# A change to a kernel

A Trainium2 kernel in Tile for eight cores. Each change is traced through the code before it is run; then its result is given, and at the end why.

## The inputs

From the reference program:

~~~python
kernel_name = 'mk_recurrent_d1_jaxref_r4_0cc78c'
_drawn_inputs = setup_float32
def setup_float32(seed: int=0):
    np.random.seed(seed)
    _w = jnp.asarray
    def _L0_attn_setup():
        import jax, jax.numpy as jnp
        import numpy as np
        B, S, D = (2, 512, 1024)
        NH, NKV = (32, 8)
        HD = D // NH
        NREP = NH // NKV
        SCALE = HD ** (-0.5)
        key = jax.random.key(0)
        kx, kq, kk, kv, ko = jax.random.split(key, 5)
        s = 0.02
        return {'x': jax.random.normal(kx, (B, S, D), dtype=jnp.float32), 'wq': jax.random.normal(kq, (D, NH * HD), dtype=jnp.float32) * s, 'wk': jax.random.normal(kk, (D, NKV * HD), dtype=jnp.float32) * s, 'wv': jax.random.normal(kv, (D, NKV * HD), dtype=jnp.float32) * s, 'wo': jax.random.normal(ko, (NH * HD, D), dtype=jnp.float32) * s}
    _L0_attn_in = _L0_attn_setup()
    def _L0_ffn_setup():
        import jax, jax.numpy as jnp
        import numpy as np
        B, S, D, O, E, R = (2, 1024, 1024, 1024, 8, 16)
        TOP_K = 2
        SCALING = 32.0 / 16.0
        key = jax.random.key(0)
        k = jax.random.split(key, 6)
        x = jax.random.normal(k[0], (B, S, D), dtype=jnp.float32)
        W_base = jax.random.normal(k[1], (O, D), dtype=jnp.float32) * 0.02
        b_base = jax.random.normal(k[2], (O,), dtype=jnp.float32) * 0.02
        W_router = jax.random.normal(k[3], (E, D), dtype=jnp.float32) * 0.01
        lora_A = jax.random.normal(k[4], (E, R, D), dtype=jnp.float32) * (1.0 / np.sqrt(D))
        lora_B = jax.random.normal(k[5], (E, O, R), dtype=jnp.float32) * 0.02
        return {'x': x, 'W_base': W_base, 'b_base': b_base, 'W_router': W_router, 'lora_A': lora_A, 'lora_B': lora_B}
    _L0_ffn_in = _L0_ffn_setup()
    _d = {'L0_attn_x': _L0_attn_in['x'], 'L0_attn_wq': _L0_attn_in['wq'], 'L0_attn_wk': _L0_attn_in['wk'], 'L0_attn_wv': _L0_attn_in['wv'], 'L0_attn_wo': _L0_attn_in['wo'], 'L0_ffn_W_base': _L0_ffn_in['W_base'], 'L0_ffn_b_base': _L0_ffn_in['b_base'], 'L0_ffn_W_router': _L0_ffn_in['W_router'], 'L0_ffn_lora_A': _L0_ffn_in['lora_A'], 'L0_ffn_lora_B': _L0_ffn_in['lora_B']}
    _x0 = _d['L0_attn_x']
    _d['L0_attn_x'] = jax.random.normal(jax.random.fold_in(jax.random.key(0), 1), (2, 2048, 1024), dtype=_x0.dtype)
    del _x0
    return _d
def setup_float32(seed=0):
    import zlib
    import numpy as np
    out = dict(_drawn_inputs(seed))
    spreads = {}
    factors = {'L0_attn_wq': 8.0,
     'L0_attn_wk': 8.0,
     'L0_attn_wv': 3.862,
     'L0_attn_wo': 3.914,
     'L0_ffn_W_base': 4.694,
     'L0_ffn_b_base': 25.433,
     'L0_ffn_W_router': 8.0,
     'L0_ffn_lora_A': 8.0,
     'L0_ffn_lora_B': 8.0}
    for name, (base, spread) in spreads.items():
        noise = np.random.default_rng([zlib.crc32(name.encode()), seed]).standard_normal(out[name].shape)
        drawn = base * np.exp(spread * noise) if base else spread * noise
        out[name] = jnp.asarray(drawn.astype(out[name].dtype))
    for name, factor in factors.items():
        out[name] = (out[name] * factor).astype(out[name].dtype)
    return out
def setup_inputs():
    return {k: jnp.asarray(v).astype(jnp.bfloat16) for k, v in setup_float32(0).items()}
~~~

## The kernel

This version passes the check below. Parts that the changes do not touch are left out, as marked.

~~~python
import concourse.bass as bass
import concourse.tile as tile
from concourse import mybir
BF = mybir.dt.bfloat16
F32 = mybir.dt.float32
U32 = mybir.dt.uint32
AF = mybir.ActivationFunctionType
ALU = mybir.AluOpType
AX = mybir.AxisListType
ALL = ("core_a", "core_b", "hbm")
GROUP = [list(range(8))]
SCALE = 32.0 ** -0.5
SHIFT = 70.0 / SCALE
NEG = -1.0e30
WARM = 8
def input_shard_spec():
    return {
        "L0_attn_wq": (None, ALL),
        "L0_attn_wk": (None, ALL),
        "L0_attn_wv": (None, ALL),
        "L0_ffn_W_base": (ALL, None),
        "L0_ffn_b_base": (ALL,),
        "L0_ffn_lora_B": (None, ALL, None),
    }
def kernel(tc, ins, outs):
    nc = tc.nc
    x = ins["L0_attn_x"].flatten_outer_dims() if hasattr(ins["L0_attn_x"], "flatten_outer_dims") else ins["L0_attn_x"][:, :, :].flatten_outer_dims()
    out = outs[0]
    pid = nc.sync.partition_id()
    row0 = pid * 128 + (pid // 4) * 1536
    from contextlib import ExitStack
    with ExitStack() as es:
        pool = lambda name, bufs: es.enter_context(tc.sbuf_pool(name=name, bufs=bufs))
        cst = pool("cst", 1)
        big = pool("big", 3)
        wk2 = pool("wk2", 2)
        ft = pool("ft", 5)
        sm = pool("sm", 2)
        ptp = pool("ptp", 6)
        ps_s = es.enter_context(tc.psum_pool(name="ps_s", bufs=2))
        ps_o = es.enter_context(tc.psum_pool(name="ps_o", bufs=1))
        ps_m = es.enter_context(tc.psum_pool(name="ps_m", bufs=2))
        def T(p, shape, dt, name, tag=None):
            return p.tile(shape, dt, name=name, tag=tag or name)
        E = mybir.EngineType
        prologue = ExitStack()
        prologue.enter_context(tc.manual_schedule(engines={E.PE, E.Activation, E.DVE, E.Pool, E.SP}))
        xo = [T(cst, [128, 1024], BF, f"xo{p}") for p in range(4)]
        def load_x(p):
            nc.sync.dma_start(out=xo[p][:], in_=x[bass.ds(row0 + p * 512, 128), :])
        load_x(0)
        load_x(1)
        wkv = T(cst, [128, 8, 64], BF, "wkv")
        nc.sync.dma_start(out=wkv[:, :, 0:32], in_=ins["L0_attn_wk"][:, :].rearrange("(k p) c -> p k c", p=128))
        nc.sync.dma_start(out=wkv[:, :, 32:64], in_=ins["L0_attn_wv"][:, :].rearrange("(k p) c -> p k c", p=128))
        wq = T(cst, [128, 8, 128], BF, "wq")
        nc.sync.dma_start(out=wq[:], in_=ins["L0_attn_wq"][:, :].rearrange("(k p) c -> p k c", p=128))
        load_x(2)
        wb_in = T(wk2, [128, 1024], BF, "wb_in", tag="yo")
        lb_in = T(cst, [128, 8, 16], BF, "lb_in")
        bcol = T(cst, [128, 1], BF, "bcol")
        la_in = T(wk2, [128, 1024], BF, "la_in", tag="yo")
        wr_in = T(ft, [8, 1024], BF, "wr_in", tag="f")
        def late_loads():
            nc.vector.tensor_copy(xo[3][:, 0:1], xall[0][:, 0, 8, 0:1])
            load_x(3)
            nc.sync.dma_start(out=wb_in[:], in_=ins["L0_ffn_W_base"][:, :])
            nc.sync.dma_start(out=lb_in[:], in_=ins["L0_ffn_lora_B"][:, :, :].rearrange("e o r -> o e r"))
            nc.sync.dma_start(out=bcol[:], in_=ins["L0_ffn_b_base"][:].rearrange("(o a) -> o a", a=1))
            nc.sync.dma_start(out=la_in[:], in_=ins["L0_ffn_lora_A"][:, :, :].flatten_outer_dims())
            nc.sync.dma_start(out=wr_in[:], in_=ins["L0_ffn_W_router"][:, :])
        wo = T(cst, [128, 8, 1024], BF, "wo")
        def const(shape, dt, name, fill, *sels, eng=None):
            t = T(cst, shape, dt, name)
            (eng or nc.gpsimd).memset(t[:], fill)
            for pattern, cmp, v, base, cm, rows in sels:
                nc.gpsimd.affine_select(out=t[rows, :], in_=t[rows, :], pattern=pattern, compare_op=cmp, fill=v, base=base, channel_multiplier=cm)
            return t
        def zeros(shape, name, eng):
            t = T(cst, shape, BF, name)
            fl = t[:]
            if len(shape) == 3:
                fl = fl.rearrange("p a b -> p (a b)")
            eng.memset(fl.bitcast(U32), 0)
            return t
        full = slice(0, 128)
        ident = const([128, 128], BF, "ident", 0.0, ([[-1, 128]], ALU.not_equal, 1.0, 0, 1, full))
        S9 = [zeros([128, 128], f"S9{p}", nc.vector) for p in range(4)]
        mhalf = const([128, 1], F32, "mhalf", -0.5, eng=nc.vector)
        onesq = const([128, 128], BF, "onesq", 1.0, eng=nc.vector)
        KT = [zeros([128, 4, 128], f"KT{b}", nc.vector) for b in range(2)]
        mbt = [zeros([128, 4, 128], f"mbt{b}", nc.vector) for b in range(2)]
        KA = [T(cst, [128, 2048], BF, f"KA{b}") for b in range(2)]
        for b in range(2):
            nc.gpsimd.memset(KA[b][:].bitcast(U32), 0x3F803F80)
        QA = [[None, None], [None, None]]
        QA[0][0] = zeros([128, 2048], "QA00", nc.gpsimd)
        V = [T(cst, [128, 16, 34], BF, f"V{b}") for b in range(2)]
        xT = [T(cst, [128, 9, 128], BF, f"xT{p}") for p in range(4)]
        RS = [T(cst, [128, 2], F32, f"RS{p}") for p in range(4)]
        VAL, VE, STT = {}, {}, {}
        def own_t(p):
            pt = T(ps_m, [128, 8, 128], BF, "ptr", tag="m")
            for k in range(8):
                nc.tensor.transpose(pt[:, k, :], xo[p][:, 128 * k:128 * k + 128], ident[:])
            nc.scalar.copy(xT[p][:, 0:8, :], pt[:])
        def stat_half(p, h):
            if h == 0:
                STT[p] = T(sm, [128, 2, 6], F32, "st")
            nc.vector.bn_stats(STT[p][:, h, :], xo[p][:, 512 * h:512 * h + 512])
        def stat_pow(p):
            mv = T(sm, [128, 2], F32, "mv")
            nc.vector.bn_aggr(mv[:], STT[p][:])
            vals = T(cst, [128, 3], F32, f"vals{p}")
            ve = T(cst, [128, 1], F32, f"ve{p}")
            nc.vector.tensor_scalar(ve[:], mv[:, 1:2], 1e-5, None, op0=ALU.add)
            nc.gpsimd.tensor_tensor(vals[:, 1:2], ve[:], mhalf[:], op=ALU.pow)
            nc.vector.tensor_copy(vals[:, 0:1], mv[:, 0:1])
            nc.vector.tensor_copy(S9[p][:, 6:7], vals[:, 0:1])
            VAL[p], VE[p] = vals, ve
        def stat_rows(p):
            vals, s9 = VAL[p], S9[p]
            nc.vector.tensor_tensor(vals[:, 2:3], VE[p][:], vals[:, 1:2], op=ALU.mult)
            nc.vector.tensor_copy(s9[:, 0:3], vals[:])
            nc.vector.tensor_tensor(s9[:, 3:6], vals[:], s9[:, 0:3], op=ALU.subtract)
            pt = T(ps_m, [128, 128], BF, "ptr1", tag="m")
            nc.tensor.transpose(pt[:], s9[:], ident[:])
            nc.vector.tensor_copy(xT[p][:, 8, :], pt[:])
        def stat_rs(p):
            nc.vector.tensor_copy(RS[p][:, 0:1], VAL[p][:, 1:2])
            nc.vector.tensor_scalar(RS[p][:, 1:2], VAL[p][:, 1:2], 0.5, None, op0=ALU.mult)
        def gather(dst, src, before=None, between=None):
            with tc.collective(replica_groups=GROUP, shared_outs=[dst[:]], sems=1) as cc:
                (s,) = cc.sems
                if before is not None:
                    before()
                inc = cc.remote_dma_broadcast_einops(dst[:].rearrange("p r k t -> p r (k t)"), src[:].rearrange("p k t -> p (k t)"), remote_sem=s, repeat="R p f -> S p R f")
                if between is not None:
                    between()
                cc.wait_inc(s, inc, acquire=[dst[:]])
        xall = [T(big, [128, 8, 9, 128], BF, f"xa{p}", tag="big") for p in range(3)]
        C = {}
        w9 = T(cst, [128, 192], BF, "w9")
        wbT = T(cst, [128, 10, 128], BF, "wbT")
        def sum_columns(src, n, name):
            o9 = T(cst, [n, 128], BF, name)
            nc.vector.memset(o9[:].bitcast(U32), 0)
            cs = T(sm, [n, 1], F32, name + "s")
            junk = T(ft, [128, 1024], BF, "junk", tag="f")
            nc.scalar.activation(junk[0:n, :], src, AF.Copy, scale=-1.0, accum_out=cs[:])
            nc.vector.tensor_copy(o9[:, 0:1], cs[:])
            nc.vector.tensor_copy(o9[:, 3:4], cs[:])
            nc.vector.tensor_tensor(o9[:, 6:7], cs[:], o9[:, 0:1], op=ALU.subtract)
            return o9
        def weight_sums():
            pc = T(ps_m, [128, 192], F32, "pc", tag="m")
            for k in range(8):
                nc.tensor.matmul(pc[:, 128:192], onesq[:], wkv[:, k, :], start=(k == 0), stop=(k == 7))
            for k in range(8):
                nc.tensor.matmul(pc[:, 0:128], onesq[:], wq[:, k, :], start=(k == 0), stop=(k == 7))
            chi = T(cst, [128, 192], BF, "chi")
            nc.vector.tensor_copy(chi[:], pc[:])
            clo = T(cst, [128, 192], F32, "clo")
            nc.vector.tensor_tensor(clo[:], pc[:], chi[:], op=ALU.subtract)
            nc.vector.tensor_scalar(clo[:], clo[:], C["cB"][:], None, op0=ALU.mult)
            nc.vector.scalar_tensor_tensor(w9[:], chi[:], C["cA"][:], clo[:], op0=ALU.mult, op1=ALU.add)
        def base_weights():
            pt = T(ps_m, [128, 8, 128], BF, "ptr", tag="m")
            for k in range(8):
                nc.tensor.transpose(pt[:, k, :], wb_in[:, 128 * k:128 * k + 128], ident[:])
            nc.scalar.copy(wbT[:, 0:8, :], pt[:])
            o9 = sum_columns(wb_in[:], 128, "wb9")
            nc.vector.tensor_copy(o9[:, 2:3], bcol[:])
            nc.vector.tensor_copy(o9[:, 5:6], bcol[:])
            pt = T(ps_m, [128, 2, 128], BF, "ptr2", tag="m")
            nc.tensor.transpose(pt[:, 0, :], lb_in[:].rearrange("o e r -> o (e r)"), ident[:])
            nc.tensor.transpose(pt[:, 1, :], o9[:], ident[:])
            nc.vector.tensor_copy(wbT[:, 8:10, :], pt[:])
        def before():
            own_t(0)
            stat_half(0, 0)
            stat_half(0, 1)
            stat_pow(0)
            stat_half(1, 0)
            stat_rows(0)
        def between():
            own_t(1)
            stat_half(1, 1)
            stat_pow(1)
            stat_half(2, 0)
            stat_half(2, 1)
            stat_pow(2)
            stat_rows(1)
            C["cA"] = const([128, 1], F32, "cA", 0.0, ([[0, 1]], ALU.not_equal, -1.0, 0, 1, full), ([[0, 1]], ALU.not_equal, -1.0, -3, 1, full))
            C["cB"] = const([128, 1], F32, "cB", 0.0, ([[0, 1]], ALU.not_equal, -1.0, -6, 1, full))
            C["sel"] = const([128, 128], BF, "sel", 0.0, ([[0, 128]], ALU.not_equal, 1.0, -1, 1, full), ([[0, 128]], ALU.not_equal, 1.0, -4, 1, full))
            weight_sums()
            QA[0][1] = zeros([128, 2048], "QA01", nc.gpsimd)
            C["cmask"] = const([128, 128], F32, "cmask", 0.0, ([[-1, 128]], ALU.is_ge, NEG, 0, 1, full))
            own_t(2)
            stat_rows(2)
            g0, g1 = slice(0, 64), slice(64, 128)
            C["MA"] = const([128, 128], BF, "MA", 1.0, *[([[1, 128]], ALU.is_ge, 0.0, -1, -2, g) for g in (g0, g1)])
            C["MB"] = const([128, 128], BF, "MB", -30000.0, *[([[-1, 128]], ALU.is_ge, 0.0, 0, 2, g) for g in (g0, g1)])
            C["dmask"] = const([128, 128], BF, "dmask", 3.0e38, ([[1, 128]], ALU.is_ge, 0.0, 0, -1, full))
            C["zero"] = const([128, 128], BF, "zero", 0.0)
            for b in range(2):
                nc.gpsimd.memset(V[b][:, :, 32:34], 2.0)
            warm = T(ps_m, [128, 512], F32, "warm", tag="m")
            for _ in range(WARM):
                nc.tensor.matmul(warm[:], ident[:], KA[0][:, 0:512], start=True, stop=True)
        def after():
            for pr in range(2):
                QA[1][pr] = zeros([128, 2048], f"QA1{pr}", nc.gpsimd)
            C["flag"] = const([128, 16], F32, "flag", 1.0)
            iota8 = T(cst, [128, 8], F32, "iota8")
            nc.gpsimd.iota(iota8[:], pattern=[[1, 8]], base=0, channel_multiplier=0, allow_small_or_imprecise_dtypes=True)
            C["iota8"] = iota8
        def last_piece():
            own_t(3)
            stat_half(3, 0)
            stat_half(3, 1)
            stat_pow(3)
            stat_rows(3)
            for p in range(4):
                stat_rs(p)
        gather(xall[0], xT[0], before, between)
        gather(xall[1], xT[1], None, after)
        sel, cA, cB, cmask, MA, MB, dmask, zero, flag, iota8 = (C[n] for n in ("sel", "cA", "cB", "cmask", "MA", "MB", "dmask", "zero", "flag", "iota8"))
        wball = T(cst, [128, 8, 10, 128], BF, "wball")
        laT = T(cst, [128, 9, 136], BF, "laT")
        def lora_weights():
            pt = T(ps_m, [128, 8, 128], BF, "ptr", tag="m")
            for k in range(8):
                nc.tensor.transpose(pt[:, k, :], la_in[:, 128 * k:128 * k + 128], ident[:])
            nc.vector.tensor_copy(laT[:, 0:8, 0:128], pt[:])
            la9 = sum_columns(la_in[:], 128, "la9")
            wr9 = sum_columns(wr_in[:], 8, "wr9")
            yield 2, 8, False
            pt = T(ps_m, [128, 8, 8], BF, "ptr8", tag="m")
            for k in range(8):
                nc.tensor.transpose(pt[:, k, :], wr_in[:, 128 * k:128 * k + 128], ident[0:8, 0:8])
            nc.vector.tensor_copy(laT[:, 0:8, 128:136], pt[:])
            yield 1, 4, False
            pt = T(ps_m, [128, 136], BF, "ptr3", tag="m")
            nc.tensor.transpose(pt[:, 0:128], la9[:], ident[:])
            nc.tensor.transpose(pt[:, 128:136], wr9[:], ident[0:8, 0:8])
            nc.vector.tensor_copy(laT[:, 8, :], pt[:])
            yield 1, 0, False
        PASS, LAT = 0.263, 0.22
        clk = {"pe": 0.0, "act": 0.0, "dve": 0.0}
        slots = [0.0, 0.0]
        INF = 1.0e9
        held = []
        deferred = []
        def pe(us):
            clk["pe"] += us
        def dve(us, after=None):
            t = max(clk["dve"], clk["pe"] + LAT if after is None else after) + us
            clk["dve"] = t
            return t
        def act(us, after=None):
            t = max(clk["act"], clk["pe"] + LAT if after is None else after) + us
            clk["act"] = t
            return t
        def take():
            i = min((0, 1), key=lambda j: slots[j])
            slots[i] = INF
            held.append(i)
        def free(t, which=0):
            slots[held.pop(which)] = t + LAT
        QS, RB, KVS, QT, MT, KVT = {}, {}, {}, {}, {}, {}
        def project_kv(p):
            xa = xall[p]
            c = slice(512 * p, 512 * p + 512)
            rb = [None, None]
            for b in range(2):
                yield 1, "small", GT[p]
                take()
                prs = T(ps_m, [128, 512], F32, "prs", tag="m")
                nc.tensor.matmul(prs[:], sel[:], xa[:, 4 * b:4 * b + 4, 8, :], start=True, stop=True)
                rb[b] = T(ft, [128, 512], F32, f"rb{b}", tag="f")
                if p == 0:
                    nc.scalar.copy(rb[b][:], prs[:])
                else:
                    nc.vector.tensor_copy(rb[b][:], prs[:])
                free(dve(0.6), -1)
                RB[b, p] = rb[b]
            yield 3, "acc", 0
            take()
            pkv = T(ps_m, [128, 512], F32, "pkv", tag="m")
            for k in range(9):
                for b in range(2):
                    nc.tensor.matmul(pkv[64 * b:64 * b + 64, :], wkv[:, k, :] if k < 8 else w9[:, 128:192], xa[:, 4 * b:4 * b + 4, k, :], start=(k == 0), stop=(k == 8))
                if k % 3 == 2 and k < 8:
                    yield 3, None, 0
            kvs = T(wk2, [128, 512], BF, "kvs")
            for b in range(2):
                r = slice(64 * b, 64 * b + 64)
                nc.vector.tensor_tensor(kvs[r, :], pkv[r, :], rb[b][r, :], op=ALU.mult)
            t = dve(1.2)
            free(t)
            for b in range(2):
                kr = slice(64 * b, 64 * b + 32)
                if p == 0:
                    for g in range(4):
                        nc.vector.tensor_copy(KT[b][32 * g:32 * g + 32, g, :], kvs[kr, 0:128])
                nc.vector.tensor_copy(KA[b][0:32, c], kvs[kr, :])
                nc.vector.tensor_copy(KA[b][64:96, c], kvs[kr, :])
            dve(0.8)
            KVS[p], KVT[p] = kvs, t
        def project_v(p):
            yield 1, "small", KVT[p]
            take()
            kvs = KVS[p]
            pv = T(ps_m, [128, 4, 4, 32], BF, "pvt", tag="m")
            for j in range(4):
                nc.tensor.transpose(pv[:, j, :, :].rearrange("t a d -> t (a d)"), kvs[:, 128 * j:128 * j + 128], ident[:])
            for bb in range(2):
                nc.vector.tensor_copy(V[bb][:, 4 * p:4 * p + 4, 0:32], pv[:, :, 2 * bb + 1, :])
            free(dve(0.3), -1)
        def project_q(p, b):
            xa = xall[p]
            c = slice(512 * p, 512 * p + 512)
            yield 3, "acc", 0
            take()
            pq = T(ps_m, [128, 512], F32, "pq", tag="m")
            for k in range(9):
                nc.tensor.matmul(pq[:], wq[:, k, :] if k < 8 else w9[:, 0:128], xa[:, 4 * b:4 * b + 4, k, :], start=(k == 0), stop=(k == 8))
                if k % 3 == 2 and k < 8:
                    yield 3, None, 0
            qs = T(wk2, [128, 512], BF, f"qs{b}")
            nc.vector.tensor_tensor(qs[:], pq[:], RB[b, p][:], op=ALU.mult)
            t = dve(0.6)
            free(t)
            for h in range(4):
                if p == 0:
                    nc.scalar.copy(QA[b][h // 2][64 * (h % 2):64 * (h % 2) + 32, c], qs[32 * h:32 * h + 32, :])
                else:
                    nc.vector.tensor_copy(QA[b][h // 2][64 * (h % 2):64 * (h % 2) + 32, c], qs[32 * h:32 * h + 32, :])
            dve(0.8)
            QS[b, p], QT[b, p] = qs, t + LAT
        def standin(p, b):
            qs = QS[b, p]
            c = slice(512 * p, 512 * p + 512)
            mx = T(sm, [128, 4, 4], F32, "mx")
            for i in range(4):
                yield 1, "small", QT[b, p]
                take()
                ps = T(ps_m, [128, 4, 128], F32, "psx", tag="m")
                nc.tensor.matmul(ps[:], qs[:, 128 * i:128 * i + 128], KT[b][:], start=True, stop=True)
                if p == 0 and i == 0:
                    tmp = T(ft, [128, 4, 128], F32, "tmpm", tag="f")
                    nc.vector.tensor_tensor(tmp[:], ps[:], cmask[:].rearrange("p (o q) -> p o q", o=1).to_broadcast([128, 4, 128]), op=ALU.add)
                    nc.vector.tensor_reduce(mx[:, i, :], tmp[:], axis=AX.X, op=ALU.max)
                    dve(0.6)
                else:
                    nc.vector.tensor_reduce(mx[:, i, :], ps[:], axis=AX.X, op=ALU.max)
                free(dve(0.6), -1)
            mb = mbt[b]
            nc.vector.tensor_scalar(mb[:].rearrange("p i (h z) -> p i h z", h=4)[:, :, :, 0], mx[:], SHIFT, -1.0, op0=ALU.add, op1=ALU.mult)
            t = dve(0.15) + LAT
            yield 1, "small", t
            take()
            pm = T(ps_m, [128, 512], BF, "pm", tag="m")
            for i in range(4):
                nc.tensor.transpose(pm[:, 128 * i:128 * i + 128], mb[:, i, :], ident[:])
            for h in range(4):
                r = 64 * (h % 2) + 32
                if p == 0 and h % 2:
                    nc.scalar.copy(QA[b][h // 2][r:r + 1, c], pm[32 * h:32 * h + 1, :])
                else:
                    nc.vector.tensor_copy(QA[b][h // 2][r:r + 1, c], pm[32 * h:32 * h + 1, :])
            t = dve(1.35)
            free(t, -1)
            MT[p, b] = t + LAT
        attT = {}
        acc = {}
        PT = {}
        def units_of(p, b):
            us = []
            for kb in range(4 * p):
                for pr in range(2):
                    us.append([(kb, pr, 0, 0)])
            d = 4 * p
            us += [[(d, pr, 0, 0)] for pr in range(2)]
            us += [[(d + 3, pr, 384, 0), (d + 1, pr, 128, 128)] for pr in range(2)]
            us += [[(d + 2, 0, 256, 0), (d + 2, 1, 256, 256)]]
            return us
        def scores(p, b, unit):
            pS = T(ps_s, [128, 2, 512], F32, "pS")
            P = T(ptp, [128, 2, 512], BF, "P")
# ... lines 393 to 410 left out
            def clamp():
                n = len(diag)
                st = diag[1] - diag[0] if n == 2 else 128
                v = P[:].rearrange("p g (c q) -> p g c q", q=st)[:, :, 0:n, 0:128]
                nc.vector.tensor_tensor(v, v, dmask[:].rearrange("p (a c q) -> p a c q", a=1, c=1).to_broadcast([128, 2, n, 128]), op=ALU.min)
            return clamp
        def values(p, b, unit):
# ... lines 418 to 425 left out
            for kb, pr, off, at in unit:
                for i in range(off // 128, 4):
                    for h in (2 * pr, 2 * pr + 1):
                        P, g, sh = PT[p, b, kb, h]
                        c = sh + 128 * i
                        nc.tensor.matmul(acc[i // 2][:, i % 2, h, :], P[:, g, c:c + 128], V[b][:, kb, 0:33], start=False, stop=(h == 3 and ((kb == d + 1 and i == 1) or (kb == d + 2 and i == 3))))
        AT = {}
        def normalise(p, b):
            rl = T(sm, [128, 4, 4, 1], F32, "rl")
            at = T(wk2, [128, 4, 4, 32], BF, "at")
            for i in range(2):
                sl = slice(2 * i, 2 * i + 2)
                nc.vector.reciprocal(rl[:, sl], acc[i][:, :, :, 32:33])
                nc.vector.tensor_tensor(at[:, sl], acc[i][:, :, :, 0:32], rl[:, sl].to_broadcast([128, 2, 4, 32]), op=ALU.mult)
            nc.vector.tensor_tensor(flag[:], flag[:], rl[:].rearrange("p a b c -> p (a b c)"), op=ALU.min)
            AT[p, b] = at
        def to_features(p, b, t):
            yield 1, "small", t
            take()
            at = AT[p, b]
            pa = T(ps_m, [128, 512], BF, "pa", tag="m")
            for i in range(4):
                nc.tensor.transpose(pa[:, 128 * i:128 * i + 128], at[:, i, :, :].rearrange("p h d -> p (h d)"), ident[:])
            nc.vector.tensor_copy(attT[p][:, b, :], pa[:])
            free(dve(0.35), -1)
            if b == 1:
                exchange(p)
                if p == 0:
                    xall.append(T(big, [128, 8, 9, 128], BF, "xa3", tag="big"))
                    gather(xall[3], xT[3])
                    GT[3] = clk["pe"] + 10.0
        G = [T(cst, [128, 1024], BF, f"G{p}") for p in range(4)]
        def gate(p, wait):
            yield 2.5, "small", wait
            take()
            pr_ = T(ps_m, [128, 136], F32, "prt", tag="m")
            for k in range(9):
                nc.tensor.matmul(pr_[:], xT[p][:, k, :], laT[:, k, :], start=(k == 0), stop=(k == 8))
            lg = T(sm, [128, 8], F32, "lg")
            nc.vector.tensor_scalar(lg[:], pr_[:, 128:136], RS[p][:, 0:1], None, op0=ALU.mult)
            m8 = T(sm, [128, 8], F32, "m8")
            i8 = T(sm, [128, 8], U32, "i8")
            nc.vector.max_with_indices(m8[:], i8[:], lg[:])
            d = T(sm, [128, 1], F32, "d")
            nc.vector.tensor_tensor(d[:], m8[:, 0:1], m8[:, 1:2], op=ALU.subtract)
            t = dve(0.6)
            fi = T(sm, [128, 2], F32, "fi")
            nc.vector.tensor_copy(fi[:], i8[:, 0:2])
            e1 = T(sm, [128, 8], F32, "e1")
            nc.vector.tensor_scalar(e1[:], iota8[:], fi[:, 0:1], None, op0=ALU.is_equal)
            e2 = T(sm, [128, 8], F32, "e2")
            nc.vector.tensor_scalar(e2[:], iota8[:], fi[:, 1:2], None, op0=ALU.is_equal)
            dve(0.3)
            th = T(sm, [128, 1], F32, "th")
            nc.scalar.activation(th[:], d[:], AF.Tanh, scale=0.5)
            yield 0, None, act(0.25, t) + LAT
            w1 = T(sm, [128, 2], F32, "w1")
            nc.vector.tensor_scalar(w1[:, 0:1], th[:], 1.0, None, op0=ALU.add)
            nc.vector.tensor_scalar(w1[:, 1:2], th[:], -1.0, 1.0, op0=ALU.mult, op1=ALU.add)
            nc.vector.tensor_scalar(e1[:], e1[:], w1[:, 0:1], None, op0=ALU.mult)
            wt = T(sm, [128, 8], F32, "wt")
            nc.vector.scalar_tensor_tensor(wt[:], e2[:], w1[:, 1:2], e1[:], op0=ALU.mult, op1=ALU.add)
            hw = T(sm, [128, 8, 16], BF, "hw")
            nc.vector.tensor_tensor(hw[:], pr_[:, 0:128].rearrange("p (e r) -> p e r", e=8), wt[:].rearrange("p (e o) -> p e o", o=1).to_broadcast([128, 8, 16]), op=ALU.mult)
            t = dve(0.5)
            free(t)
            yield 0.3, "small", t + LAT
            take()
            hT = T(sm, [128, 128], BF, "hT")
            pth = T(ps_m, [128, 128], BF, "pth", tag="m")
            nc.tensor.transpose(pth[:], hw[:].rearrange("p e r -> p (e r)"), ident[:])
            nc.vector.tensor_copy(hT[:], pth[:])
            th_ = dve(0.15) + LAT
            free(th_, -1)
            for n in range(2):
                yield 3, "acc", 0
                take()
                pf = T(ps_m, [128, 512], F32, "pf", tag="m")
                ws = wball[:, 4 * n:4 * n + 4]
                for k in range(8):
                    nc.tensor.matmul(pf[:], xT[p][:, k, :], ws[:, :, k, :], start=(k == 0), stop=False)
                    if k == 2:
                        yield 3, None, 0
                    if k == 5:
                        yield 4, None, th_
                nc.tensor.matmul(pf[:], xT[p][:, 8, :], ws[:, :, 9, :], start=False, stop=False)
                nc.tensor.matmul(pf[:], hT[:], ws[:, :, 8, :], start=False, stop=True)
                tt = T(ft, [128, 512], F32, "tt", tag="f")
                nc.scalar.activation(tt[:], pf[:], AF.Tanh, scale=RS[p][:, 1:2])
                yield 0, None, act(0.49) + LAT
                nc.vector.scalar_tensor_tensor(G[p][:, 512 * n:512 * n + 512], tt[:], 1.0, pf[:], op0=ALU.add, op1=ALU.mult)
                free(dve(0.6))
        AR = {}
        def exchange(p):
            ar = T(wk2, [128, 8, 128], BF, "ar")
            AR[p] = ar
            with tc.collective(replica_groups=GROUP, shared_outs=[ar[:]], sems=1) as cc:
                (s,) = cc.sems
                inc = cc.remote_dma_broadcast_einops(ar[:], attT[p][:].rearrange("p b (j t) -> p (b j) t", t=128), remote_sem=s, rearrange="R p S f -> S p R f")
                cc.wait_inc(s, inc, acquire=[ar[:]])
        def finish(p):
            ar = AR[p]
            yo = T(wk2, [128, 1024], BF, "yo")
            for n in range(2):
                sl = slice(512 * n, 512 * n + 512)
                yield 3, "acc", XT[p]
                take()
                pp = T(ps_m, [128, 512], F32, "pp", tag="m")
                for k in range(8):
                    nc.tensor.matmul(pp[:], ar[:, k, :], wo[:, k, sl], start=(k == 0), stop=(k == 7))
                    if k % 3 == 2:
                        yield (3 if k == 2 else 2), None, 0
                y = T(ft, [128, 512], F32, "y", tag="f")
                nc.vector.scalar_tensor_tensor(y[:], pp[:], RS[p][:, 0:1], G[p][:, sl], op0=ALU.mult, op1=ALU.mult)
                free(dve(0.6))
                nc.vector.tensor_tensor(yo[:, sl], y[:], xo[p][:, sl], op=ALU.add)
                dve(0.6)
            oa = T(big, [128, 8, 1024], BF, f"oa{p}", tag="big")
            with tc.collective(replica_groups=GROUP, shared_outs=[oa[:]], sems=1) as cc:
                (s,) = cc.sems
                inc = cc.remote_dma_broadcast_einops(oa[:], yo[:], remote_sem=s, repeat="R p f -> S p R f")
                cc.wait_inc(s, inc, acquire=[oa[:]])
            for b in range(2):
                nc.sync.dma_start(out=out[b, 512 * p:512 * p + 512, :].rearrange("(j t) o -> t j o", t=128), in_=oa[:, 4 * b:4 * b + 4, :])
        def load_wo():
            yield 0, None, 0
            nc.vector.tensor_copy(wo[:, 0, 0:1], QS[0, 1][:, 0:1])
            dve(0.07)
            nc.sync.dma_start(out=wo[:], in_=ins["L0_attn_wo"][:, :].rearrange("(k p) c -> p k c", p=128))
        def lora_weights():
            yield 2, "small", 0
            take()
            pt = T(ps_m, [128, 8, 128], BF, "ptr", tag="m")
            for k in range(8):
                nc.tensor.transpose(pt[:, k, :], la_in[:, 128 * k:128 * k + 128], ident[:])
            nc.vector.tensor_copy(laT[:, 0:8, 0:128], pt[:])
            free(dve(0.6), -1)
            yield 1, "small", 0
            take()
            pt = T(ps_m, [128, 8, 8], BF, "ptr8", tag="m")
            for k in range(8):
                nc.tensor.transpose(pt[:, k, :], wr_in[:, 128 * k:128 * k + 128], ident[0:8, 0:8])
            nc.vector.tensor_copy(laT[:, 0:8, 128:136], pt[:])
            free(dve(0.1), -1)
            yield 0, None, 0
            la9 = sum_columns(la_in[:], 128, "la9")
            act(1.0, 0)
            yield 0, None, 0
            wr9 = sum_columns(wr_in[:], 8, "wr9")
            t = act(1.0, 0)
            t = dve(0.5, t + LAT)
            yield 1, "small", t + LAT
            take()
            pt = T(ps_m, [128, 136], BF, "ptr3", tag="m")
            nc.tensor.transpose(pt[:, 0:128], la9[:], ident[:])
            nc.tensor.transpose(pt[:, 128:136], wr9[:], ident[0:8, 0:8])
            nc.vector.tensor_copy(laT[:, 8, :], pt[:])
            free(dve(0.15), -1)
        def run(*gens):
            for g in gens:
                for _ in g:
                    pass
        GT, XT = {0: 0.0, 1: 0.0, 2: 0.0, 3: INF}, {}
        run(project_kv(0), project_q(0, 0), standin(0, 0), project_v(0))
        late_loads()
        base_weights()
        last_piece()
        flag, iota8 = C["flag"], C["iota8"]
        prologue.close()
        es.enter_context(tc.manual_schedule(engines={E.PE, E.Activation, E.DVE}))
        gather(xall[2], xT[2])
        gather(wball, wbT)
        for k_ in clk:
            clk[k_] = 0.0
        slots[0] = slots[1] = 0.0
        held.clear()
        MT[0, 0] = 0.0
        GT[2] = 2.0
        wb_ready = 12.0
        units = [(p, b, u) for p in range(4) for b in range(2) for u in units_of(p, b)]
        N = len(units)
        start = {}
        for i, (p, b, u) in enumerate(units):
            start.setdefault((p, b), i)
        class Stream:
            def __init__(self):
                self.items = []
                self.cur = None
                self.next = None
            def add(self, when, make, need=None):
                self.items.append((when, make, need))
            def head(self, i):
                while self.cur is None and self.items:
                    when, make, need = self.items[0]
                    if i < when or (need is not None and not need()):
                        return None
                    self.items.pop(0)
                    self.cur = make()
                    self.next = next(self.cur, None)
                    if self.next is None:
                        self.cur = None
                return self.next if self.cur is not None else None
            def step(self):
                pe(self.next[0] * PASS)
                self.next = next(self.cur, None)
                if self.next is None:
                    self.cur = None
        ST = {n: Stream() for n in "NSAB"}
# ... lines 634 to 654 left out
        def run_clamps(force=None):
            while clamps and (clamps[0][1] <= clk["pe"] + 0.1 or (force is not None and clamps[0][0] <= force)):
                j, t, fn = clamps.pop(0)
                fn()
                pv_ready[j] = dve(0.33, t) + LAT
# ... lines 660 to 676 left out
        def scores_time():
# ... lines 678 to 686 left out
            if i >= 2:
                t = max(t, exp_done[i - 2], exp_done[i - 1] - 0.45)
            return t
        def do_pv():
# ... lines 691 to 695 left out
            if u[0][0] == 4 * p + 2:
                normalise(p, b)
                t = dve(1.1) + LAT
                state["norm"] = t
                ST["N"].add(0, lambda: to_features(p, b, t))
                XT[p] = t + 6.0
        def pv_time():
            if not pvq:
                return INF
            j = pvq[0]
            if j != state["i"] - 1 or True:
                t = pv_ready[j]
            p, b, u = units[j]
            if t >= INF:
                t = exp_done[j] + 0.7
            if u[0][0] == 0 and u[0][1] == 0:
                t = max(t, state["norm"])
            return t
        S = ST["S"]
        ST["A"].add(0, lambda: project_q(0, 1))
        S.add(0, lambda: standin(0, 1), lambda: (1, 0) in QS)
        for p in range(1, 4):
            w = start[p - 1, 0]
            ST["A"].add(w, lambda p=p: project_kv(p), lambda p=p: len(xall) > p)
            ST["A"].add(w, lambda p=p: project_v(p))
            for b in range(2):
                ST["A"].add(w, lambda p=p, b=b: project_q(p, b))
                S.add(w, lambda p=p, b=b: standin(p, b), lambda p=p, b=b: (b, p) in QS)
        B = ST["B"]
        B.add(0, lora_weights)
        B.add(0, load_wo, lambda: (0, 1) in QS)
        for p in range(2):
            B.add(0, lambda p=p: gate(p, wb_ready))
        B.add(start[2, 0], lambda: finish(0), lambda: 0 in AR)
        B.add(0, lambda: gate(2, 0))
        B.add(0, lambda: gate(3, 0))
        for p in (1, 2):
            B.add(0, lambda p=p: finish(p), lambda p=p: p in AR)
        PACE = {0: 6.3, 1: 3.2, 2: 2.9, 3: 1.0}
        passes = 0.0
        target = 0.0
        while state["i"] < N or pvq or any(ST[n].head(N) is not None or ST[n].items for n in "NSAB"):
            i = state["i"]
            now = clk["pe"]
            run_clamps()
            ts = scores_time()
# ... lines 742 to 745 left out
            paced = passes >= target or i >= N
            if ts <= lim and paced:
                pick = "scores"
            elif len(pvq) > 3 and tv <= lim:
                pick = "pv"
            else:
                for n in "NSAB":
                    if tf[n] <= lim:
                        pick = n
                        break
                if pick is None and tv <= lim:
                    pick = "pv"
                if pick is None:
                    cand = [(tv + 0.01, "pv"), (ts, "scores")] + [(tf[n], n) for n in "NSAB"]
                    t, pick = min(cand)
                    assert t < INF, (i, N, pvq, tf, slots, owner)
                    clk["pe"] = max(now, t)
            if pick == "scores":
                n = 2 if i + 1 < N else 1
# ... lines 765 to 774 left out
~~~

## The check

Each version is built for the chip and then run in the instruction-level simulator with its race detector on. The run must end, and the outputs must be finite and agree with the reference within bounds. A version can fail by a data race, a semaphore race, a deadlock, NaN or inf, wrong values, a read of memory that it has not written, or a refusal by the build. The simulator fills memory that was never written with NaN and refuses most reads of bytes that still belong to an earlier tile. Tile gives a tile its slot at its first write; tiles of one tag take their slots in the order in which the code first writes them, while other ready work may be reordered; a deadlock over slots is found when the kernel is built.

## Change 1, to the kernel above

~~~diff
--- before.py
+++ after.py
@@ -55,18 +55,18 @@
         nc.sync.dma_start(out=wkv[:, :, 32:64], in_=ins["L0_attn_wv"][:, :].rearrange("(k p) c -> p k c", p=128))
         wq = T(cst, [128, 8, 128], BF, "wq")
         nc.sync.dma_start(out=wq[:], in_=ins["L0_attn_wq"][:, :].rearrange("(k p) c -> p k c", p=128))
-        load_x(2)
         wb_in = T(wk2, [128, 1024], BF, "wb_in", tag="yo")
+        nc.sync.dma_start(out=wb_in[:], in_=ins["L0_ffn_W_base"][:, :])
         lb_in = T(cst, [128, 8, 16], BF, "lb_in")
+        nc.sync.dma_start(out=lb_in[:], in_=ins["L0_ffn_lora_B"][:, :, :].rearrange("e o r -> o e r"))
         bcol = T(cst, [128, 1], BF, "bcol")
+        nc.sync.dma_start(out=bcol[:], in_=ins["L0_ffn_b_base"][:].rearrange("(o a) -> o a", a=1))
         la_in = T(wk2, [128, 1024], BF, "la_in", tag="yo")
         wr_in = T(ft, [8, 1024], BF, "wr_in", tag="f")
-        def late_loads():
-            nc.vector.tensor_copy(xo[3][:, 0:1], xall[0][:, 0, 8, 0:1])
+        def late_loads(gate_tile):
+            nc.vector.tensor_copy(xo[2][:, 0:1], gate_tile)
+            load_x(2)
             load_x(3)
-            nc.sync.dma_start(out=wb_in[:], in_=ins["L0_ffn_W_base"][:, :])
-            nc.sync.dma_start(out=lb_in[:], in_=ins["L0_ffn_lora_B"][:, :, :].rearrange("e o r -> o e r"))
-            nc.sync.dma_start(out=bcol[:], in_=ins["L0_ffn_b_base"][:].rearrange("(o a) -> o a", a=1))
             nc.sync.dma_start(out=la_in[:], in_=ins["L0_ffn_lora_A"][:, :, :].flatten_outer_dims())
             nc.sync.dma_start(out=wr_in[:], in_=ins["L0_ffn_W_router"][:, :])
         wo = T(cst, [128, 8, 1024], BF, "wo")
@@ -100,7 +100,7 @@
         RS = [T(cst, [128, 2], F32, f"RS{p}") for p in range(4)]
         VAL, VE, STT = {}, {}, {}
         def own_t(p):
-            pt = T(ps_m, [128, 8, 128], BF, "ptr", tag="m")
+            pt = T(ps_s, [128, 8, 128], BF, "ptr", tag="pS")
             for k in range(8):
                 nc.tensor.transpose(pt[:, k, :], xo[p][:, 128 * k:128 * k + 128], ident[:])
             nc.scalar.copy(xT[p][:, 0:8, :], pt[:])
@@ -118,12 +118,15 @@
             nc.vector.tensor_copy(vals[:, 0:1], mv[:, 0:1])
             nc.vector.tensor_copy(S9[p][:, 6:7], vals[:, 0:1])
             VAL[p], VE[p] = vals, ve
-        def stat_rows(p):
+        def s9_values(p):
             vals, s9 = VAL[p], S9[p]
             nc.vector.tensor_tensor(vals[:, 2:3], VE[p][:], vals[:, 1:2], op=ALU.mult)
             nc.vector.tensor_copy(s9[:, 0:3], vals[:])
             nc.vector.tensor_tensor(s9[:, 3:6], vals[:], s9[:, 0:3], op=ALU.subtract)
-            pt = T(ps_m, [128, 128], BF, "ptr1", tag="m")
+        def stat_rows(p):
+            s9_values(p)
+            s9 = S9[p]
+            pt = T(ps_s, [128, 128], BF, "ptr1", tag="pS")
             nc.tensor.transpose(pt[:], s9[:], ident[:])
             nc.vector.tensor_copy(xT[p][:, 8, :], pt[:])
         def stat_rs(p):
@@ -153,7 +156,7 @@
             nc.vector.tensor_tensor(o9[:, 6:7], cs[:], o9[:, 0:1], op=ALU.subtract)
             return o9
         def weight_sums():
-            pc = T(ps_m, [128, 192], F32, "pc", tag="m")
+            pc = T(ps_s, [128, 192], F32, "pc", tag="pS")
             for k in range(8):
                 nc.tensor.matmul(pc[:, 128:192], onesq[:], wkv[:, k, :], start=(k == 0), stop=(k == 7))
             for k in range(8):
@@ -164,15 +167,16 @@
             nc.vector.tensor_tensor(clo[:], pc[:], chi[:], op=ALU.subtract)
             nc.vector.tensor_scalar(clo[:], clo[:], C["cB"][:], None, op0=ALU.mult)
             nc.vector.scalar_tensor_tensor(w9[:], chi[:], C["cA"][:], clo[:], op0=ALU.mult, op1=ALU.add)
+            late_loads(w9[:, 0:1])
         def base_weights():
-            pt = T(ps_m, [128, 8, 128], BF, "ptr", tag="m")
+            pt = T(ps_s, [128, 8, 128], BF, "ptr", tag="pS")
             for k in range(8):
                 nc.tensor.transpose(pt[:, k, :], wb_in[:, 128 * k:128 * k + 128], ident[:])
             nc.scalar.copy(wbT[:, 0:8, :], pt[:])
             o9 = sum_columns(wb_in[:], 128, "wb9")
             nc.vector.tensor_copy(o9[:, 2:3], bcol[:])
             nc.vector.tensor_copy(o9[:, 5:6], bcol[:])
-            pt = T(ps_m, [128, 2, 128], BF, "ptr2", tag="m")
+            pt = T(ps_s, [128, 2, 128], BF, "ptr2", tag="pS")
             nc.tensor.transpose(pt[:, 0, :], lb_in[:].rearrange("o e r -> o (e r)"), ident[:])
             nc.tensor.transpose(pt[:, 1, :], o9[:], ident[:])
             nc.vector.tensor_copy(wbT[:, 8:10, :], pt[:])
@@ -187,18 +191,16 @@
             own_t(1)
             stat_half(1, 1)
             stat_pow(1)
-            stat_half(2, 0)
-            stat_half(2, 1)
-            stat_pow(2)
             stat_rows(1)
             C["cA"] = const([128, 1], F32, "cA", 0.0, ([[0, 1]], ALU.not_equal, -1.0, 0, 1, full), ([[0, 1]], ALU.not_equal, -1.0, -3, 1, full))
             C["cB"] = const([128, 1], F32, "cB", 0.0, ([[0, 1]], ALU.not_equal, -1.0, -6, 1, full))
             C["sel"] = const([128, 128], BF, "sel", 0.0, ([[0, 128]], ALU.not_equal, 1.0, -1, 1, full), ([[0, 128]], ALU.not_equal, 1.0, -4, 1, full))
             weight_sums()
+            base_weights()
+            for p in range(2):
+                stat_rs(p)
             QA[0][1] = zeros([128, 2048], "QA01", nc.gpsimd)
             C["cmask"] = const([128, 128], F32, "cmask", 0.0, ([[-1, 128]], ALU.is_ge, NEG, 0, 1, full))
-            own_t(2)
-            stat_rows(2)
             g0, g1 = slice(0, 64), slice(64, 128)
             C["MA"] = const([128, 128], BF, "MA", 1.0, *[([[1, 128]], ALU.is_ge, 0.0, -1, -2, g) for g in (g0, g1)])
             C["MB"] = const([128, 128], BF, "MB", -30000.0, *[([[-1, 128]], ALU.is_ge, 0.0, 0, 2, g) for g in (g0, g1)])
@@ -206,7 +208,7 @@
             C["zero"] = const([128, 128], BF, "zero", 0.0)
             for b in range(2):
                 nc.gpsimd.memset(V[b][:, :, 32:34], 2.0)
-            warm = T(ps_m, [128, 512], F32, "warm", tag="m")
+            warm = T(ps_s, [128, 512], F32, "warm", tag="pS")
             for _ in range(WARM):
                 nc.tensor.matmul(warm[:], ident[:], KA[0][:, 0:512], start=True, stop=True)
         def after():
@@ -216,37 +218,11 @@
             iota8 = T(cst, [128, 8], F32, "iota8")
             nc.gpsimd.iota(iota8[:], pattern=[[1, 8]], base=0, channel_multiplier=0, allow_small_or_imprecise_dtypes=True)
             C["iota8"] = iota8
-        def last_piece():
-            own_t(3)
-            stat_half(3, 0)
-            stat_half(3, 1)
-            stat_pow(3)
-            stat_rows(3)
-            for p in range(4):
-                stat_rs(p)
         gather(xall[0], xT[0], before, between)
-        gather(xall[1], xT[1], None, after)
+        wball = T(cst, [128, 8, 10, 128], BF, "wball")
+        gather(wball, wbT, None, after)
         sel, cA, cB, cmask, MA, MB, dmask, zero, flag, iota8 = (C[n] for n in ("sel", "cA", "cB", "cmask", "MA", "MB", "dmask", "zero", "flag", "iota8"))
-        wball = T(cst, [128, 8, 10, 128], BF, "wball")
         laT = T(cst, [128, 9, 136], BF, "laT")
-        def lora_weights():
-            pt = T(ps_m, [128, 8, 128], BF, "ptr", tag="m")
-            for k in range(8):
-                nc.tensor.transpose(pt[:, k, :], la_in[:, 128 * k:128 * k + 128], ident[:])
-            nc.vector.tensor_copy(laT[:, 0:8, 0:128], pt[:])
-            la9 = sum_columns(la_in[:], 128, "la9")
-            wr9 = sum_columns(wr_in[:], 8, "wr9")
-            yield 2, 8, False
-            pt = T(ps_m, [128, 8, 8], BF, "ptr8", tag="m")
-            for k in range(8):
-                nc.tensor.transpose(pt[:, k, :], wr_in[:, 128 * k:128 * k + 128], ident[0:8, 0:8])
-            nc.vector.tensor_copy(laT[:, 0:8, 128:136], pt[:])
-            yield 1, 4, False
-            pt = T(ps_m, [128, 136], BF, "ptr3", tag="m")
-            nc.tensor.transpose(pt[:, 0:128], la9[:], ident[:])
-            nc.tensor.transpose(pt[:, 128:136], wr9[:], ident[0:8, 0:8])
-            nc.vector.tensor_copy(laT[:, 8, :], pt[:])
-            yield 1, 0, False
         PASS, LAT = 0.263, 0.22
         clk = {"pe": 0.0, "act": 0.0, "dve": 0.0}
         slots = [0.0, 0.0]
@@ -344,18 +320,22 @@
             qs = QS[b, p]
             c = slice(512 * p, 512 * p + 512)
             mx = T(sm, [128, 4, 4], F32, "mx")
-            for i in range(4):
+            groups = [(0,), (1,), (2, 3)] if p == 0 else [(0, 1), (2, 3)]
+            for grp in groups:
                 yield 1, "small", QT[b, p]
                 take()
-                ps = T(ps_m, [128, 4, 128], F32, "psx", tag="m")
-                nc.tensor.matmul(ps[:], qs[:, 128 * i:128 * i + 128], KT[b][:], start=True, stop=True)
-                if p == 0 and i == 0:
+                first = p == 0 and grp[0] == 0
+                nk = 128 if first else 64
+                ps = T(ps_m, [128, len(grp), 4, nk], F32, "psx", tag="m")
+                for j, i in enumerate(grp):
+                    nc.tensor.matmul(ps[:, j], qs[:, 128 * i:128 * i + 128], KT[b][:, :, 0:nk], start=True, stop=True)
+                if first:
                     tmp = T(ft, [128, 4, 128], F32, "tmpm", tag="f")
-                    nc.vector.tensor_tensor(tmp[:], ps[:], cmask[:].rearrange("p (o q) -> p o q", o=1).to_broadcast([128, 4, 128]), op=ALU.add)
-                    nc.vector.tensor_reduce(mx[:, i, :], tmp[:], axis=AX.X, op=ALU.max)
+                    nc.vector.tensor_tensor(tmp[:], ps[:, 0], cmask[:].rearrange("p (o q) -> p o q", o=1).to_broadcast([128, 4, 128]), op=ALU.add)
+                    nc.vector.tensor_reduce(mx[:, 0, :], tmp[:], axis=AX.X, op=ALU.max)
                     dve(0.6)
                 else:
-                    nc.vector.tensor_reduce(mx[:, i, :], ps[:], axis=AX.X, op=ALU.max)
+                    nc.vector.tensor_reduce(mx[:, grp[0]:grp[0] + len(grp), :], ps[:], axis=AX.X, op=ALU.max)
                 free(dve(0.6), -1)
             mb = mbt[b]
             nc.vector.tensor_scalar(mb[:].rearrange("p i (h z) -> p i h z", h=4)[:, :, :, 0], mx[:], SHIFT, -1.0, op0=ALU.add, op1=ALU.mult)
@@ -585,23 +565,42 @@
             for g in gens:
                 for _ in g:
                     pass
-        GT, XT = {0: 0.0, 1: 0.0, 2: 0.0, 3: INF}, {}
-        run(project_kv(0), project_q(0, 0), standin(0, 0), project_v(0))
-        late_loads()
-        base_weights()
-        last_piece()
+        def own_pieces(p):
+            yield 2, "small", 3.0
+            take()
+            pt = T(ps_m, [128, 8, 128], BF, "ptr", tag="m")
+            for k in range(8):
+                nc.tensor.transpose(pt[:, k, :], xo[p][:, 128 * k:128 * k + 128], ident[:])
+            nc.scalar.copy(xT[p][:, 0:8, :], pt[:])
+            free(act(0.904), -1)
+        def late_stats():
+            yield 0, None, 6.0
+            def stats():
+                for p in (2, 3):
+                    stat_half(p, 0)
+                    stat_half(p, 1)
+                    stat_pow(p)
+                    dve(1.5)
+            gather(xall[1], xT[1], None, stats)
+            t = clk["dve"] + 1.0
+            for p in (2, 3):
+                yield 0, None, t
+                s9_values(p)
+                t2 = dve(0.25) + LAT
+                yield 0.4, "small", t2
+                take()
+                pt = T(ps_m, [128, 128], BF, "ptr1", tag="m")
+                nc.tensor.transpose(pt[:], S9[p][:], ident[:])
+                nc.vector.tensor_copy(xT[p][:, 8, :], pt[:])
+                free(dve(0.15), -1)
+                stat_rs(p)
+                dve(0.15)
+            gather(xall[2], xT[2])
+        prologue.close()
+        es.enter_context(tc.manual_schedule(engines={E.PE, E.Activation, E.DVE, E.Pool}))
         flag, iota8 = C["flag"], C["iota8"]
-        prologue.close()
-        es.enter_context(tc.manual_schedule(engines={E.PE, E.Activation, E.DVE}))
-        gather(xall[2], xT[2])
-        gather(wball, wbT)
-        for k_ in clk:
-            clk[k_] = 0.0
-        slots[0] = slots[1] = 0.0
-        held.clear()
-        MT[0, 0] = 0.0
-        GT[2] = 2.0
-        wb_ready = 12.0
+        GT, XT = {0: 0.0, 1: 16.5, 2: 24.5, 3: INF}, {}
+        wb_ready = 10.5
         units = [(p, b, u) for p in range(4) for b in range(2) for u in units_of(p, b)]
         N = len(units)
         start = {}
@@ -712,6 +711,10 @@
                 t = max(t, state["norm"])
             return t
         S = ST["S"]
+        ST["A"].add(0, lambda: project_kv(0))
+        ST["A"].add(0, lambda: project_q(0, 0))
+        S.add(0, lambda: standin(0, 0), lambda: (0, 0) in QS)
+        ST["A"].add(0, lambda: project_v(0))
         ST["A"].add(0, lambda: project_q(0, 1))
         S.add(0, lambda: standin(0, 1), lambda: (1, 0) in QS)
         for p in range(1, 4):
@@ -722,16 +725,19 @@
                 ST["A"].add(w, lambda p=p, b=b: project_q(p, b))
                 S.add(w, lambda p=p, b=b: standin(p, b), lambda p=p, b=b: (b, p) in QS)
         B = ST["B"]
+        B.add(0, lambda: own_pieces(2), lambda: (0, 0) in QS)
+        B.add(0, lambda: own_pieces(3))
         B.add(0, lora_weights)
+        B.add(0, late_stats, lambda: (0, 0) in MT)
+        B.add(0, lambda: gate(0, wb_ready))
+        B.add(0, lambda: gate(1, wb_ready))
         B.add(0, load_wo, lambda: (0, 1) in QS)
-        for p in range(2):
-            B.add(0, lambda p=p: gate(p, wb_ready))
+        B.add(0, lambda: gate(2, 0))
         B.add(start[2, 0], lambda: finish(0), lambda: 0 in AR)
-        B.add(0, lambda: gate(2, 0))
         B.add(0, lambda: gate(3, 0))
         for p in (1, 2):
             B.add(0, lambda p=p: finish(p), lambda p=p: p in AR)
-        PACE = {0: 6.3, 1: 3.2, 2: 2.9, 3: 1.0}
+        PACE = {0: 4.5, 1: 3.2, 2: 2.3, 3: 1.0}
         passes = 0.0
         target = 0.0
         while state["i"] < N or pvq or any(ST[n].head(N) is not None or ST[n].items for n in "NSAB"):
~~~

### Trace

1. Hunks in order.
- Loads: `wb_in`, `lb_in` and `bcol` load early; `late_loads(gate_tile)` gates `xo[2]` and then loads `xo[2]`, `xo[3]`, `la_in`, `wr_in`.
- `own_t`, `stat_rows`, `weight_sums`, `base_weights`, `warm`: PSUM moves from `ps_m` tag "m" to `ps_s` tag "pS".
- `s9_values` is split from `stat_rows`; `late_loads(w9[:, 0:1])` ends `weight_sums`.
- `between`: pieces 2 leave; `base_weights()` and `stat_rs` for 0 and 1 enter.
- `last_piece` and the first `lora_weights` go; the second gather is `wball`.
- `standin`: query tiles grouped, 64 keys except in the first group of piece 0.
- New generators `own_pieces`, `late_stats`; Pool joins the main manual schedule; clock resets go; `GT[1]=16.5`, `GT[2]=24.5`.
- Streams: piece 0 enters S and A, new entries enter B, and the PACE figures change.

2. Does the gate order the x loads? DVE writes `xo[2][:, 0:1]` from `w9`; the DMA of `load_x(2)` then writes the same bytes, a WAW that Tile tracks. `xo[3]` has no gate of its own and needs none: its first writer is now its own DMA. The other moved loads are first writes too, and their readers are tracked.

3. PSUM size. `pS` is [128,2,512] F32, 4 KiB, two slots, four banks. The moved tiles are at most 2 KiB: `ptr` is 8*128*2 = 2048 B, `pc` is 768 B, `warm` is 2048 B. The slot is the maximum of the tag, so no bank is added. `pc` holds two sequential accumulation groups in one bank at disjoint columns: 8 matmuls into 128:192 finish before the first `start` for 0:128. The Trainium skill's PSUM page says `first_mm` clears bits, not data, so the finished columns stay.

4. Names and first writes in `between`. `weight_sums` reads `C["cA"]` and `C["cB"]`, made just above. `base_weights` reads `wb_in`, `lb_in`, `bcol`, loaded in the prologue, and writes all of `wbT`: 0:8 and 8:10. `wball` is made before `gather(wball, wbT, None, after)`. `stat_rs(0)` and `stat_rs(1)` read `VAL`, filled by `stat_pow(0)` and `stat_pow(1)`. `flag` and `iota8` come from `after`, run inside that gather, before the tuple unpack.

5. Tag "f", five slots. First writes are now `wr_in`, the `wb9` junk, `rb0`, `rb1`, `tmpm`. Can the sixth tile, the second `tmpm` or the `la9` junk, starve? `wr_in` lives until the `wr9` activation and the `ptr8` transposes. The `wb9` junk ends at its activation, so one slot is free by then; `rb0` ends at `project_q(0,0)`. A pool that hands out free slots meets this. Only a strict rotation would return to `wr_in`; Tile takes slots from a free pool, so this closes.

6. Tag "yo": `wb_in` and `la_in` fill the two slots; the first `finish` is later than both readers. Tag "st" has two slots: pieces 0 and 1 in the prologue, 2 and 3 later, each ended by `bn_aggr`.

7. `standin` shapes. For p=0: group (0,) has nk=128, tile [128,1,4,128], 2048 B; (1,) has nk=64, 1024 B; (2,3) is [128,2,4,64], 2048 B. For p≥1 two groups of 2048 B. Each output is within one bank. In (2,3) the second `start=True` clears bits over the bank; the first half was written by a single complete matmul and stays. The reduce over X gives [128,2,4], matching `mx[:, 2:4, :]`. For (0,), `tmp` and `ps[:, 0]` are both [128,4,128]. All four rows of `mx` are written.

8. Does a 64-key maximum spoil values? The reference is lowered by SHIFT = 70/SCALE, i.e. exponent about s - m - 70. With wq and wk near std 0.16 and D=1024, q and k have std about 5, so scaled scores have std about 26. A 64-key maximum lies near 60; a 2048-key one near 90. The exponent is then about -40, far from overflow at 88, and underflow needs a whole row some 17 below -70. Keys 0:64 are causally visible for every query tile from i=1 on; tile 0 keeps `cmask` over 128. Softmax is invariant to the shift, so the values hold.

9. Order of emission: can `project_kv(1)` read `xall[1]` before its gather is written in the code? Its need, `len(xall) > p`, is true at once, so only `GT[1] = 16.5` holds it. `late_stats` yields at 6.0 once `(0,0)` is in `MT`; ahead of it in B stand two `own_pieces` at 3.0 and `lora_weights`, a few microseconds. When nothing is ready the smallest time is picked, so 6.0 goes before 16.5. The margin is about ten microseconds of model time. `xall[2]` ends the same generator, before 24.5. The exact `tf` lines are left out, so this is likely rather than proven.

10. Can values of piece 0 read `V[0]` before `project_v(0)`? In A it follows `project_q(0,0)` with time `KVT[0]`, past by then. `standin(0,0)` yields with waits on DVE and slots, during which A is ready; A also precedes the fallback "pv". `V` columns 32:34 were set in the prologue. `do_pv` and `start_time` are partly left out; nothing printed breaks the order.

11. Pool queue in the main phase. `late_stats` emits the broadcast, then two `pow` ops through `stats`, then `wait_inc`. `s9_values` on DVE needs `vals[:, 1:2]` from `pow`, ahead of that wait. Pool earlier waits only for `xall[0]` and `wball`, whose sends hang on prologue work on every core. Could a cycle form across cores? All cores emit the same collective order: xa0, wball, xa1, xa2, exchange 0, xa3. No send needs a later receive.

12. `xT[2]`, `xT[3]`: chunks 0:8 by `own_pieces`, chunk 8 by `late_stats`, both earlier in B than `gate(2)` and `gate(3)`; RS 2 and 3 also. `gather(xall[2])` follows both. `gather(xall[3])` is emitted in `to_features(0,1)`, after all units of p=0, late against `late_stats` near 9. `xa3` needs the xa0 slot, whose last reader `project_q(0,1)` precedes those units. In `own_pieces`, `take` and `free(..., -1)` have no yield between them, so `held` stays paired.

13. Weighing: no certain fault appears. The riskiest new access is the read of `xall[1]` in `project_kv(1)`, held behind its gather by `yield 1, "small", GT[p]` with 16.5 against the 6.0 of `late_stats`. Second is slot pressure in "f". The forecast is a pass, with a residue for the unseen picker lines and the stricter Pool order.

Verdict before the run: it passes the check (chance of passing: 70 in 100).

### Result

The version read memory that it had not written, or went out of bounds.

~~~text
concourse.bass_interp.WorkerFailure: Worker process crashed during simulation: 1 (exit code 1), 2 (exit code 1), 3 (exit code 1), 6 (exit code 1)
Worker 1 raised RuntimeError: Attempt to read data for sbuf tensor xa1_187 (id: 43) accessed memory that's uninitialized
(The other workers' errors are in this exception's `raised`, and on stderr.)
~~~

## Trying a fix

The message names `xa1`, the tile `xall[1]`, on worker 1. Its readers are `project_kv(1)` and `project_q(1, b)`; its sole writer is the gather that change 1 moved from the prologue into `late_stats`. A read emitted after that `cc.wait_inc` waits for the data, so a read emitted ahead of it is the likely fault. `len(xall) > p` is true from the start, and 16.5 is only a model time. `late_stats` waits in B, after two `own_pieces` and `lora_weights`, and every other stream is picked before B. The picker is partly left out, so the overtaking is likely, not shown. Repair must order emission: `GT` is INF until the gather is emitted. `yield` would capture that INF, so the stream's need must test it. `xall[2]` has the same slip, as has gather 3, which reads `xT[3]`.

~~~diff
--- before.py
+++ after.py
@@ -583,4 +583,5 @@
                     dve(1.5)
             gather(xall[1], xT[1], None, stats)
+            GT[1] = max(16.5, clk["pe"] + 10.0)
             t = clk["dve"] + 1.0
             for p in (2, 3):
@@ -597,8 +598,9 @@
                 dve(0.15)
             gather(xall[2], xT[2])
+            GT[2] = max(24.5, clk["pe"] + 10.0)
         prologue.close()
         es.enter_context(tc.manual_schedule(engines={E.PE, E.Activation, E.DVE, E.Pool}))
         flag, iota8 = C["flag"], C["iota8"]
-        GT, XT = {0: 0.0, 1: 16.5, 2: 24.5, 3: INF}, {}
+        GT, XT = {0: 0.0, 1: INF, 2: INF, 3: INF}, {}
         wb_ready = 10.5
         units = [(p, b, u) for p in range(4) for b in range(2) for u in units_of(p, b)]
@@ -697,5 +699,5 @@
                 t = dve(1.1) + LAT
                 state["norm"] = t
-                ST["N"].add(0, lambda: to_features(p, b, t))
+                ST["N"].add(0, lambda: to_features(p, b, t), lambda: (p, b) != (0, 1) or GT[2] < INF)
                 XT[p] = t + 6.0
         def pv_time():
@@ -720,5 +722,5 @@
         for p in range(1, 4):
             w = start[p - 1, 0]
-            ST["A"].add(w, lambda p=p: project_kv(p), lambda p=p: len(xall) > p)
+            ST["A"].add(w, lambda p=p: project_kv(p), lambda p=p: GT[p] < INF)
             ST["A"].add(w, lambda p=p: project_v(p))
             for b in range(2):
~~~

Each `project_kv(p)` is now created only after its gather stands in the code, and gather 3 only after `late_stats` has filled `xT[3]`. `late_stats` needs only piece 0 and earlier B entries, so no cycle of needs arises. A blocked A leaves B free to run. Remaining risks are an unseen picker line that mishandles a blocked stream, the `at` slots while N waits, and a hidden second fault in the reordered schedule, slot order or values. Chance of passing: 66 in 100.

The patched version passed the check.

The pass bears out that the missing order between gather and reader was the fault; nothing was run on a chip. The patch cures it. That the picker let the reader overtake rested on left-out lines. The guards for `xall[2]` and gather 3 were not tested alone. The N guard also holds back `exchange(0)`, which does not read `xT[3]`. `V[0]` is still ordered before its readers in `values` by stream times, with no printed guard.

## Why change 1 failed

The rule is how `cc.wait_inc` works: by default it executes nothing, and this core's later reads and writes of the `acquire=` buffer wait for the count. A read emitted before it does not wait for that count. Before the change, `gather(xall[1], xT[1], None, after)` stood in straight-line code ahead of all streams, so the weak guard did no harm.

A chip would be harmed: nothing would make the matmul wait for the gathered data, so it would use whatever bytes are there (not run).

The trace in hindsight. Step 9 asked the right question and closed it wrongly. It saw that the need is "true at once", then relied on "6.0 goes before 16.5". That is the choice of `min(cand)`, which runs only while nothing is ready; otherwise `for n in "NSAB"` serves B last of the streams.

The margin of "about ten microseconds" was not counted. Printed yields of `project_kv(0)`, both `project_q`, both `standin` of piece 0, `project_v(0)`, two `own_pieces` and `lora_weights` give 11+18+8+1+4+4 = 46 passes, about 12.1 at `PASS` 0.263. Score units, values and DVE waits come on top, so 16.5 is no safe distance. A time estimate was accepted where a program-order condition was needed.

Step 11's fixed order "xa0, wball, xa1, xa2, exchange 0, xa3" was likewise assumed: nothing printed in the failing version holds `exchange(0)` behind `late_stats`; the patched version adds that order. Step 11 also counts `wait_inc` as a wait in the Pool queue ("ahead of that wait"); these calls do not set `block_collective=True`, so by themselves they hold no engine. Step 12's "`late_stats` near 9" rests on the same time estimate as step 9, and the runs speak against relying on it. Step 13 named the right access but repeated the weak closure.

To carry over. When a gather moves from straight-line code into a generator that a time model schedules, check that each reader is emitted after the gather. Its place in the code, its place in one stream or a guard that tests the emission can ensure this. A test that the tile exists, where the tile is made ahead of its gather, or that an estimated time has passed, cannot.
